# Filler matmuls on the TensorEngine during the opening parts of the attention stage

A Trainium2 kernel in raw Bass, reviewed for correctness before it was run.

## The reference

~~~python
import numpy as np
import jax
import jax.numpy as jnp
def _softmax(x, axis=-1):
    return jax.nn.softmax(x, axis=axis)
def _gelu(x):
    return jax.nn.gelu(x, approximate=True)
def _silu(x):
    return jax.nn.silu(x)
def _sigmoid(x):
    return jax.nn.sigmoid(x)
def _layernorm(x, axis=-1, eps=1e-05):
    m = jnp.mean(x, axis=axis, keepdims=True)
    v = jnp.var(x, axis=axis, keepdims=True)
    return (x - m) / jnp.sqrt(v + eps)
def _scatter_add(tgt, idx, src, axis=0):
    return tgt.at[idx].add(src)
def _segment_sum(src, seg, n):
    return jax.ops.segment_sum(src, seg, n)
kernel_name = 'mk_seq_postln_d1_jaxref_r4_68da40'
def setup_inputs(seed: int=0):
    np.random.seed(seed)
    _w = jnp.asarray
    def _L0_attn_setup():
        import jax, jax.numpy as jnp
        from jax import lax
        import numpy as np
        import math
        EMBED_DIM = 256
        NUM_HEADS = 16
        REDUCTION = 2
        key = jax.random.key(seed)
        ks = jax.random.split(key, 11)
        B, N, C = (2, 1024, EMBED_DIM)
        s = 1.0 / math.sqrt(C)
        return {'x': jax.random.normal(ks[0], (B, N, C), jnp.float32), 'q_w': jax.random.normal(ks[1], (C, C), jnp.float32) * s, 'q_b': jax.random.normal(ks[2], (C,), jnp.float32) * s, 'k_w': jax.random.normal(ks[3], (C, C), jnp.float32) * s, 'k_b': jax.random.normal(ks[4], (C,), jnp.float32) * s, 'v_w': jax.random.normal(ks[5], (C, C), jnp.float32) * s, 'v_b': jax.random.normal(ks[6], (C,), jnp.float32) * s, 'conv_w': jax.random.normal(ks[7], (C, 1, 3), jnp.float32) * 0.5, 'conv_b': jax.random.normal(ks[8], (C,), jnp.float32) * 0.1, 'out_w': jax.random.normal(ks[9], (C, C), jnp.float32) * s, 'out_b': jax.random.normal(ks[10], (C,), jnp.float32) * s}
    _L0_attn_in = _L0_attn_setup()
    def _L0_ffn_setup():
        import jax, jax.numpy as jnp
        import numpy as np
        B, S, H, F, G = (8, 512, 256, 1024, 128)
        EPS = 1e-05
        def _dequant(q, scales, g):
            K, N = q.shape
            w = (q.astype(jnp.float32) - 128.0).reshape(K // g, g, N) * scales[:, None, :]
            return w.reshape(K, N)
        key = jax.random.key(seed)
        ks = jax.random.split(key, 8)
        x = jax.random.normal(ks[0], (B, S, H), dtype=jnp.float32)
        ln_gamma = jnp.ones((H,), jnp.float32)
        ln_beta = jnp.zeros((H,), jnp.float32)
        fc1_q = jax.random.randint(ks[1], (H, F), 0, 64, dtype=jnp.int32)
        fc2_q = jax.random.randint(ks[2], (F, H), 0, 64, dtype=jnp.int32)
        fc1_scales = jax.random.uniform(ks[3], (H // G, F), jnp.float32) * 0.02 + 0.001
        fc2_scales = jax.random.uniform(ks[4], (F // G, H), jnp.float32) * 0.02 + 0.001
        fc1_bias = jax.random.normal(ks[5], (F,), jnp.float32) * 0.02
        fc2_bias = jax.random.normal(ks[6], (H,), jnp.float32) * 0.02
        return {'x': x, 'ln_gamma': ln_gamma, 'ln_beta': ln_beta, 'fc1_q': fc1_q, 'fc1_scales': fc1_scales, 'fc1_bias': fc1_bias, 'fc2_q': fc2_q, 'fc2_scales': fc2_scales, 'fc2_bias': fc2_bias}
    _L0_ffn_in = _L0_ffn_setup()
    _d = {'L0_attn_x': _L0_attn_in['x'], 'L0_attn_q_w': _L0_attn_in['q_w'], 'L0_attn_q_b': _L0_attn_in['q_b'], 'L0_attn_k_w': _L0_attn_in['k_w'], 'L0_attn_k_b': _L0_attn_in['k_b'], 'L0_attn_v_w': _L0_attn_in['v_w'], 'L0_attn_v_b': _L0_attn_in['v_b'], 'L0_attn_conv_w': _L0_attn_in['conv_w'], 'L0_attn_conv_b': _L0_attn_in['conv_b'], 'L0_attn_out_w': _L0_attn_in['out_w'], 'L0_attn_out_b': _L0_attn_in['out_b'], 'L0_ffn_ln_gamma': _L0_ffn_in['ln_gamma'], 'L0_ffn_ln_beta': _L0_ffn_in['ln_beta'], 'L0_ffn_fc1_q': _L0_ffn_in['fc1_q'], 'L0_ffn_fc1_scales': _L0_ffn_in['fc1_scales'], 'L0_ffn_fc1_bias': _L0_ffn_in['fc1_bias'], 'L0_ffn_fc2_q': _L0_ffn_in['fc2_q'], 'L0_ffn_fc2_scales': _L0_ffn_in['fc2_scales'], 'L0_ffn_fc2_bias': _L0_ffn_in['fc2_bias']}
    _x0 = _d['L0_attn_x']
    _d['L0_attn_x'] = jax.random.normal(jax.random.fold_in(jax.random.key(seed), 1), (8, 2048, 256), dtype=_x0.dtype)
    del _x0
    return _d
def reference(L0_attn_x, L0_attn_q_w, L0_attn_q_b, L0_attn_k_w, L0_attn_k_b, L0_attn_v_w, L0_attn_v_b, L0_attn_conv_w, L0_attn_conv_b, L0_attn_out_w, L0_attn_out_b, L0_ffn_ln_gamma, L0_ffn_ln_beta, L0_ffn_fc1_q, L0_ffn_fc1_scales, L0_ffn_fc1_bias, L0_ffn_fc2_q, L0_ffn_fc2_scales, L0_ffn_fc2_bias):
    def _L0_attn_ref(x, q_w, q_b, k_w, k_b, v_w, v_b, conv_w, conv_b, out_w, out_b):
        import jax, jax.numpy as jnp
        from jax import lax
        import numpy as np
        import math
        EMBED_DIM = 256
        NUM_HEADS = 16
        REDUCTION = 2
        B, N, C = x.shape
        H = NUM_HEADS
        D = C // H
        scale = 1.0 / math.sqrt(D)
        q = x @ q_w.T + q_b
        xd = jnp.transpose(x, (0, 2, 1))
        xd = lax.conv_general_dilated(xd, conv_w, window_strides=(REDUCTION,), padding=[(1, 1)], feature_group_count=C, dimension_numbers=('NCH', 'OIH', 'NCH'))
        xd = xd + conv_b[None, :, None]
        xd = jnp.transpose(xd, (0, 2, 1))
        k = xd @ k_w.T + k_b
        v = xd @ v_w.T + v_b
        Nk = k.shape[1]
        q = q.reshape(B, N, H, D).transpose(0, 2, 1, 3)
        k = k.reshape(B, Nk, H, D).transpose(0, 2, 1, 3)
        v = v.reshape(B, Nk, H, D).transpose(0, 2, 1, 3)
        att = jnp.einsum('bhnd,bhmd->bhnm', q, k) * scale
        att = jax.nn.softmax(att, axis=-1)
        out = jnp.einsum('bhnm,bhmd->bhnd', att, v)
        out = out.transpose(0, 2, 1, 3).reshape(B, N, C)
        return out @ out_w.T + out_b
    def _L0_ffn_ref(x, ln_gamma, ln_beta, fc1_q, fc1_scales, fc1_bias, fc2_q, fc2_scales, fc2_bias):
        import jax, jax.numpy as jnp
        import numpy as np
        B, S, H, F, G = (8, 512, 256, 1024, 128)
        EPS = 1e-05
        def _dequant(q, scales, g):
            K, N = q.shape
            w = (q.astype(jnp.float32) - 128.0).reshape(K // g, g, N) * scales[:, None, :]
            return w.reshape(K, N)
        residual = x
        mu = jnp.mean(x, axis=-1, keepdims=True)
        var = jnp.mean(jnp.square(x - mu), axis=-1, keepdims=True)
        h = (x - mu) * jax.lax.rsqrt(var + EPS) * ln_gamma + ln_beta
        hf = h.reshape(-1, H)
        w1 = _dequant(fc1_q, fc1_scales, G)
        y = hf @ w1 + fc1_bias
        y = jax.nn.silu(y)
        w2 = _dequant(fc2_q, fc2_scales, G)
        z = y @ w2 + fc2_bias
        return residual + 0.5 * z.reshape(residual.shape)
    x = L0_attn_x
    x = _layernorm(x + _L0_attn_ref(x, L0_attn_q_w, L0_attn_q_b, L0_attn_k_w, L0_attn_k_b, L0_attn_v_w, L0_attn_v_b, L0_attn_conv_w, L0_attn_conv_b, L0_attn_out_w, L0_attn_out_b), axis=-1)
    x = _layernorm(x + _L0_ffn_ref(x, L0_ffn_ln_gamma, L0_ffn_ln_beta, L0_ffn_fc1_q, L0_ffn_fc1_scales, L0_ffn_fc1_bias, L0_ffn_fc2_q, L0_ffn_fc2_scales, L0_ffn_fc2_bias), axis=-1)
    return x
_drawn_inputs = setup_inputs
def setup_inputs(seed=0):
    import zlib
    import numpy as np
    out = dict(_drawn_inputs(seed))
    spreads = {'L0_ffn_ln_gamma': (1.0, 0.2), 'L0_ffn_ln_beta': (0.0, 0.1)}
    factors = {'L0_attn_q_b': 26.569,
     'L0_attn_k_b': 200.0,
     'L0_attn_v_b': 3.293,
     'L0_attn_conv_b': 2.745,
     'L0_attn_out_b': 2.714,
     'L0_ffn_fc1_bias': 63.989,
     'L0_ffn_fc2_bias': 200.0}
    for name, (base, spread) in spreads.items():
        noise = np.random.default_rng([zlib.crc32(name.encode()), seed]).standard_normal(out[name].shape)
        drawn = base * np.exp(spread * noise) if base else spread * noise
        out[name] = jnp.asarray(drawn.astype(out[name].dtype))
    for name, factor in factors.items():
        out[name] = (out[name] * factor).astype(out[name].dtype)
    return out
~~~

## The kernel before

This version passed the check below.

Parts that the change does not touch are left out, as marked.

~~~python
from contextlib import ExitStack
import concourse.bass as bass
from concourse import mybir
F32 = mybir.dt.float32
F32R = mybir.dt.float32r
I32 = mybir.dt.int32
ALU = mybir.AluOpType
ACT = mybir.ActivationFunctionType
AX = mybir.AxisListType
P = 128
B, N, C = 8, 2048, 256
H, D = 16, 16
NK = N // 2
F = 1024
QB = 512
NB = B * N // QB
BPB = N // QB
CC = C // P
FC = F // P
TT = QB // P
KB = QB // 2
KT = NK // P
G = 4
HG = H // G
KROWS = 3 * D
HALF = P // 2
VC = 2 * D
DEN = NB * H // P
STEPS = G * KT
LEAD = 12
EARLY = 5
EPS = 1e-5
QB_C, KB_C, VB_C, CB_C, GA_C, BE_C, CW_C, B1_C = 0, 2, 4, 6, 8, 10, 12, 18
NCOLS = B1_C + FC
OB_R, B2_R, S1_R, S2_R = 0, C, 2 * C, 2 * C + CC * F
NROWS = S2_R + FC * C
def build_layer(nc, x, x_c, wq_t, wk_t, wv_t, wo_t, w1_q, w2_q, cols, rows, out):
    x_blk = x.rearrange("(n t p) c -> n p t c", t=TT, p=P)
    out_blk = out.rearrange("(n t p) c -> n p t c", t=TT, p=P)
    scratch = lambda name, shape: nc.dram_tensor(name, shape, F32, kind="Internal").ap()
    q_hi_d, q_lo_d = scratch("q_hi_d", [NB, C, QB]), scratch("q_lo_d", [NB, C, QB])
    k_hi_d, k_lo_d = scratch("k_hi_d", [B, C, NK]), scratch("k_lo_d", [B, C, NK])
    v_d = scratch("v_d", [B, P, G, KT * HG * D])
    x_cols = x_c.rearrange("b (c p) n -> b p c n", p=P)
    o_d = scratch("o_d", [NB, H, VC, QB])
# ... lines 46 to 48 left out
    with ExitStack() as whole:
        keep = lambda name, shape, dt=F32: whole.enter_context(nc.sbuf_tensor(name, shape, dt))
# ... lines 51 to 60 left out
        with ExitStack() as until_finish:
            room = lambda name, shape, dt=F32: until_finish.enter_context(nc.sbuf_tensor(name, shape, dt, side="right"))
            q_s = [room(f"q_s{g}", [P, 2, QB], F32R) for g in range(G)]
            k_s = [room(f"k_s{g}", [P, 2, NK], F32R) for g in range(G)]
            v_s = [room(f"v_s{g}", [P, KT, HG, VC]) for g in range(G)]
            q_loaded = [until_finish.enter_context(nc.semaphore(f"q_loaded{g}")) for g in range(G)]
            kv_loaded = [until_finish.enter_context(nc.semaphore(f"kv_loaded{g}")) for g in range(G)]
            w_int, w_s = room("w_int", [P, CC, F], I32), room("w_s", [P, CC, F])
            w1_f = room("w1_f", [P, CC, F])
            first_ps = [until_finish.enter_context(nc.psum_tensor(f"first_ps{i}", [P, 2, NK // 2], F32)) for i in range(2)]
            half_max = [room(f"half_max{i}", [P, 2, 2 * TT, 2]) for i in range(2)]
            first_mm, first_used = (until_finish.enter_context(nc.semaphore(n)) for n in ("first_mm", "first_used"))
            w_loaded = until_finish.enter_context(nc.semaphore("w_loaded"))
            with ExitStack() as until_attention:
                wq, wk, wv = (until_attention.enter_context(nc.sbuf_tensor(n, [P, CC, C], F32, side="right")) for n in ("wq", "wk", "wv"))
                project(nc, locals())
            two = range(2)
            mark = lambda name: whole.enter_context(nc.semaphore(name))
# ... lines 79 to 92 left out
def stage(nc):
    ctx = ExitStack()
    sb = lambda name, shape, dt=F32: ctx.enter_context(nc.sbuf_tensor(name, shape, dt))
    ps = lambda name, shape: ctx.enter_context(nc.psum_tensor(name, shape, F32))
    sem = lambda name: ctx.enter_context(nc.semaphore(name))
    return ctx, sb, ps, sem
def load_q(sp, e, n, g):
    for h in range(2):
        for r, src in enumerate((e["q_hi_d"], e["q_hi_d"], e["q_lo_d"])):
            heads = src[n][g * HG * D:(g + 1) * HG * D, :].rearrange("(a h d) t -> h d a t", h=2, d=D)
            at = h * HALF + r * D
            sp.dma_start(e["q_s"][g][at:at + D, :, :].bitcast(F32), heads[h]).then_inc(e["q_loaded"][g], 16)
def load_kv(sp, e, b, g):
    for h in range(2):
        for r, src in enumerate((e["k_hi_d"], e["k_lo_d"], e["k_hi_d"])):
            heads = src[b][g * HG * D:(g + 1) * HG * D, :].rearrange("(a h d) t -> h d a t", h=2, d=D)
            at = h * HALF + r * D
            sp.dma_start(e["k_s"][g][at:at + D, :, :].bitcast(F32), heads[h]).then_inc(e["kv_loaded"][g], 16)
    vs = e["v_d"][b][:, g, :].rearrange("p (a d) -> p a d", d=D)
    sp.dma_start(e["v_s"][g][:, :, :, :].rearrange("p t h c -> p (t h) c")[:, :, 0:D], vs).then_inc(e["kv_loaded"][g], 16)
def load_rows(sp, e, n, j):
    sp.dma_start(e["x_res"][j][:, :, :], e["x_blk"][n]).then_inc(e["in_loaded"][j], 16)
    for c in range(CC):
        heads = slice(c * P // D, (c + 1) * P // D)
        sp.dma_start(e["num"][j][:, c, :], e["o_d"][n][heads, 0:D, :]).then_inc(e["in_loaded"][j], 16)
def load_rden(sp, e, n, j):
    for c in range(CC):
        heads = slice(c * P // D, (c + 1) * P // D)
        each_row = e["rden_d"][n][heads, :].unsqueeze(1).to_broadcast([P // D, D, QB])
        sp.dma_start(e["rden"][j][:, c, :], each_row).then_inc(e["in_loaded"][j], 16)
# ... lines 123 to 133 left out
def project(nc, e):
    x_cols, col, wq, wk, wv, qb_scaled, v_s = (e[k] for k in ("x_cols", "col", "wq", "wk", "wv", "qb_scaled", "v_s"))
    q_hi_d, q_lo_d, k_hi_d, k_lo_d, v_d = (e[k] for k in ("q_hi_d", "q_lo_d", "k_hi_d", "k_lo_d", "v_d"))
    ident, wo, ob, b2_half, minus_half, k_s = (e[k] for k in ("ident", "wo", "ob", "b2_half", "minus_half", "k_s"))
    q_s, first_ps, half_max, first_mm, first_used, q_loaded, kv_loaded = (
        e[k] for k in ("q_s", "first_ps", "half_max", "first_mm", "first_used", "q_loaded", "kv_loaded"))
    ctx, sb, ps, sem = stage(nc)
    with ctx:
# ... lines 142 to 168 left out
        ST = 5 * 16
        CU = 2 * CC
# ... lines 171 to 178 left out
        def _(sp):
            def load(b, j):
                sp.dma_start(x_t[j][:, :, :], x_cols[b][:, :, j * QB:(j + 1) * QB]).then_inc(x_loaded[j], 16)
            def store(b, j):
# ... lines 183 to 189 left out
                sp.dma_start(by_row(q_lo_d[m]), q_lo[i][:, :, :].bitcast(F32)).then_inc(stored[i], 16)
                keys = slice(j * KB, (j + 1) * KB)
                sp.dma_start(by_row(k_hi_d[b])[:, :, keys], k_hi[i][:, :, :].bitcast(F32)).then_inc(stored[i], 16)
                sp.dma_start(by_row(k_lo_d[b])[:, :, keys], k_lo[i][:, :, :].bitcast(F32)).then_inc(stored[i], 16)
                tiles = slice(j * KB // P * HG * D, (j + 1) * KB // P * HG * D)
                sp.dma_start(v_d[b][:, :, tiles], v_f[i][:, :, :, :].rearrange("p g t x -> p g (t x)")).then_inc(stored[i], 16)
            sp.sem_inc(begun, 1)
# ... lines 197 to 236 left out
        def _(pe):
# ... lines 238 to 261 left out
            def bias_rows():
# ... lines 263 to 265 left out
                pe.wait_ge(q_up, CC * NB + CC)
                pe.matmul(bias_ps[:, 1, :], half[:, :], row[:, B2_R:B2_R + C], start=True, stop=True).then_inc(bias_up, 1)
                for c in range(CC):
                    pe.matmul(bias_ps[:, 0, :], vb_wide[:, c, :], wo[:, c, :], start=c == 0, stop=False)
                pe.matmul(bias_ps[:, 0, :], ones[0:1, :], row[:, OB_R:OB_R + C], start=False, stop=True).then_inc(bias_up, 1)
            pe.wait_ge(q_loaded[0], 6 * 16)
            pe.wait_ge(kv_loaded[0], 7 * 16)
            for part in range(EARLY):
                t, a = part // 2, part % 2
                for keys in two:
                    if part > 0:
                        pe.wait_ge(first_used, 2 * (part - 1) + keys + 1)
                    for h in two:
                        at = slice(h * HALF, h * HALF + KROWS)
                        last = pe.matmul(first_ps[keys][:, h, :], q_s[0][at, a, t * P:(t + 1) * P],
                                         k_s[0][at, a, keys * 512:(keys + 1) * 512], start=True, stop=True)
                    last.then_inc(first_mm, 1)
                if part == 0:
                    bias_rows()
            pe.sem_inc(first_used, 2)
# ... lines 286 to 306 left out
        def _(dve):
# ... lines 308 to 332 left out
                dve.wait_ge(stored[i], 1 + BPB * ST // 2 * b + ST * (j // 2))
                dve.wait_ge(q_up, CC * m + 2 * CC)
                dve.tensor_copy(q_hi[i][:, :, :], q_f[i][:, :, :]).then_inc(hi_up, 1)
                dve.wait_ge(k_up, 1 + CC * m + CC)
                dve.tensor_copy(k_hi[i][:, :, :], k_f[i][:, :, :]).then_inc(hi_up, 1)
            for g in range(G):
                dve.memset(v_s[g][:, :, :, :], 1.0).then_inc(ones_up, 1)
            dve.wait_ge(col_loaded, 16)
            dve.tensor_scalar(qb_scaled[:, :], col[:, QB_C:QB_C + CC], float(D) ** -0.5, None, ALU.mult).then_inc(qb_up, 1)
            dve.wait_ge(consts, 3)
            for c in range(CC):
                dve.tensor_scalar(vb_wide[:, c, :], ones[:, :], col[:, VB_C + c:VB_C + c + 1], None,
                                  ALU.mult).then_inc(vb_up, 1)
            convolve(0, 0)
            with dve.Fori(0, B - 1) as b:
                for j in range(BPB):
                    convolve(b + (j + 1) // BPB, (j + 1) % BPB)
                    upper_halves(b, j)
            for j in range(BPB):
                if j + 1 < BPB:
                    convolve(B - 1, j + 1)
                upper_halves(B - 1, j)
            for part in range(EARLY):
                t, a = part // 2, part % 2
                for keys in two:
                    dve.wait_ge(first_mm, 2 * part + keys + 1)
                    dve.reduce_max(half_max[0][:, :, a * TT + t, keys], first_ps[keys][:, :, :], AX.X).then_inc(first_used, 1)
            dve.wait_ge(bias_up, 2)
            dve.tensor_copy(b2_half[:, :, :], bias_ps[:, 1, :].unsqueeze(1).to_broadcast([P, TT, C]))
            dve.tensor_copy(ob[:, :, :], bias_ps[:, 0, :].unsqueeze(1).to_broadcast([P, TT, C]))
        @block.gpsimd
        def _(pool):
            pool.memset(ones[:, :], 1.0).then_inc(consts, 1)
            pool.memset(half[:, :], 0.5).then_inc(consts, 1)
            pool.memset(minus_half[:, :], -0.5).then_inc(consts, 1)
            pool.memset(ident[:, :], 0.0).then_inc(masked, 1)
            pool.wait_ge(masked, 1)
            pool.affine_select(out=ident[:, :], in_=ident[:, :], compare_op=ALU.not_equal, fill=1.0, base=0,
                               pattern=[[-1, P]], channel_multiplier=1).then_inc(masked, 1)
            pool.wait_ge(masked, 2)
            for g in range(G):
                for h in range(2):
                    pool.memset(k_s[g][h * HALF + 2 * D:(h + 1) * HALF, :, :].bitcast(F32), 1.0).then_inc(masked, 1)
            pool.wait_ge(masked, 2 + 2 * G)
            with pool.Fori(0, B) as b:
                for j in range(BPB):
                    m, i = BPB * b + j, j % 2
                    pool.wait_ge(stored[i], 1 + BPB * ST // 2 * b + ST * (j // 2))
                    pool.wait_ge(hi_up, 2 * m + 1)
                    pool.tensor_tensor(q_lo[i][:, :, :], q_f[i][:, :, :], q_hi[i][:, :, :].bitcast(F32),
                                       ALU.subtract).then_inc(lo_up, 1)
                    pool.wait_ge(hi_up, 2 * m + 2)
                    pool.tensor_tensor(k_lo[i][:, :, :], k_f[i][:, :, :], k_hi[i][:, :, :].bitcast(F32),
                                       ALU.subtract).then_inc(lo_up, 1)
def attention(nc, e):
    o_d, all_dens, all_rdens, ident, q_s, k_s, v_s, q_loaded, kv_loaded = (
        e[k] for k in ("o_d", "all_dens", "all_rdens", "ident", "q_s", "k_s", "v_s", "q_loaded", "kv_loaded"))
    x_res, num, rden, r1, x1, hid, h_hi, h_lo, shift, stats, mv, var_e, rstd, wo, ob, b2_half, minus_half = (
        e[k] for k in ("x_res", "num", "rden", "r1", "x1", "hid", "h_hi", "h_lo", "shift", "stats", "mv", "var_e", "rstd",
                       "wo", "ob", "b2_half", "minus_half"))
    in_loaded, st, pw, shifted, attn_up, xob_up, proj_mm, r1_up, x1_up, x1b_up, hid_up, ht_mm, hhi_up, hlo_up = (
        e[k] for k in ("in_loaded", "st", "pw", "shifted", "attn_up", "xob_up", "proj_mm", "r1_up", "x1_up", "x1b_up",
                       "hid_up", "ht_mm", "hhi_up", "hlo_up"))
    col, b1, w_int, w_s, w1_f, w_loaded = (e[k] for k in ("col", "b1", "w_int", "w_s", "w1_f", "w_loaded"))
    w1_hi, w1_lo, w2_hi, w2_lo = (e[k] for k in ("w1_hi", "w1_lo", "w2_hi", "w2_lo"))
    first_ps, half_max, first_mm, first_used = (e[k] for k in ("first_ps", "half_max", "first_mm", "first_used"))
    ctx, sb, ps, sem = stage(nc)
    with ctx:
        two, groups = range(2), range(G)
        RING = 3
        probs = [sb(f"probs{i}", [P, HG, QB]) for i in two]
        neg_max = [sb(f"neg_max{i}", [P, TT * HG]) for i in two]
        max_row = [sb(f"max_row{i}", [TT * HG, P], F32R) for i in two]
        o_sb = [sb(f"o_sb{i}", [P, QB]) for i in two]
        dens = [sb(f"dens{k}", [P, QB]) for k in range(DEN - 1)]
        score_ps = [ps(f"score_ps{i}", [P, QB]) for i in range(RING)]
        pv_ps = ps("pv_ps", [P, QB])
        m_loaded = [sem(f"m_loaded{g}") for g in groups]
        o_stored = [sem(f"o_stored{i}") for i in two]
        maxed, turned, row_up = (sem(n) for n in ("maxed", "max_turned", "row_up"))
        scored, exped, pv_done, o_up = (sem(n) for n in ("scored", "exped", "pv_done", "o_up"))
        den_loaded, rden_up, rden_stored = sem("early_den_loaded"), sem("early_rden_up"), sem("early_rden_stored")
        begun = sem("sp_begun2")
        w_up, w_used, b1_mm, b1_up = sem("w_up"), sem("w_used"), sem("b1_mm"), sem("b1_up")
        QL, KVL, ML, OS = 6 * 16, 7 * 16, 2 * 16, 16
        half_rows = range(2)
        LD = (1 + 2 * CC) * 16
        ROWS_AT = STEPS - 7
        warm = sb("warm", [P, 1])
        FIRSTS = 2 * STEPS * NB
        TURN = (2 * KT - LEAD) % KT
        AFTER = TURN + 2
        def bank(s, u):
            return score_ps[(4 * s + u + (s - AFTER + KT) // KT) % RING]
        assert (4 * STEPS + G) % RING == 0
        block = ctx.enter_context(nc.Block())
        @block.sync
        def _(sp):
            def load_max(n, g):
                sp.wait_ge(row_up, 1 + G * n + g + 1)
                sp.wait_ge(begun, 1)
                for h in half_rows:
                    at = h * HALF + KROWS
                    row = q_s[g][at:at + 1, :, :].rearrange("p a (t q) -> p (a t) q", t=TT)
                    sp.dma_start(row.bitcast(F32), max_row[g % 2][h * 2 * TT:(h + 1) * 2 * TT, :].bitcast(F32))\
                        .then_inc(m_loaded[g], 16)
            def one_block(n, refill, next_kv):
                for g in groups:
                    if g + 1 < G:
                        load_max(n, g + 1)
                    elif refill:
                        load_max(n + 1, 0)
                    if refill:
                        if next_kv is None:
                            sp.wait_ge(scored, 4 * (STEPS * n + KT * (g + 1)))
                        else:
                            sp.wait_ge(pv_done, STEPS * n + KT * (g + 1) + 2)
                            sp.wait_ge(begun, 1)
                            load_kv(sp, e, next_kv, g)
                            sp.wait_ge(kv_loaded[g], KVL * (next_kv + 1))
                        sp.wait_ge(begun, 1)
                        load_q(sp, e, n + 1, g)
                    if not refill and g == G - 2:
                        sp.wait_ge(rden_up, 1)
                        sp.dma_start(all_rdens[0], dens[0][:, :]).then_inc(rden_stored, 16)
                        sp.wait_ge(rden_stored, 16)
                        for i in two:
                            load_rden(sp, e, i, i)
                    sp.wait_ge(o_up, 1 + G * n + g + 1)
                    sp.wait_ge(begun, 1)
                    heads = o_d[n][g * HG:(g + 1) * HG, :, :].rearrange("h c t -> (h c) t")
                    sp.dma_start(heads, o_sb[g % 2][:, :]).then_inc(o_stored[g % 2], 16)
            sp.sem_inc(begun, 1)
            for given in (*o_stored, *m_loaded, o_up, row_up, ht_mm, hlo_up, r1_up, x1b_up, hid_up):
                sp.sem_inc(given, 1)
            load_max(0, 0)
            for g in groups[2:]:
                load_kv(sp, e, 0, g)
                load_q(sp, e, 0, g)
            with sp.Fori(0, B - 1) as b:
                for j in range(BPB):
                    one_block(BPB * b + j, True, b + 1 if j == BPB - 1 else None)
            for j in range(BPB - 1):
                one_block(BPB * (B - 1) + j, True, None)
            for i in two:
                sp.wait_ge(o_stored[i], 1 + OS * (DEN - 1) * P // H * G // 2)
            for k in range(DEN - 1):
                sp.dma_start(dens[k][:, :], all_dens[k]).then_inc(den_loaded, 16)
            for i in two:
                load_rows(sp, e, i, i)
            one_block(NB - 1, False, None)
            sp.wait_ge(rden_up, DEN - 1)
            for k in range(1, DEN - 1):
                sp.dma_start(all_rdens[k], dens[k][:, :]).then_inc(rden_stored, 16)
            sp.wait_ge(rden_stored, 16 * (DEN - 1))
            for i in two:
                sp.wait_ge(o_stored[i], 1 + OS * NB * G // 2)
        @block.tensor
        def _(pe):
            def first(n, part, u):
                g, r = part // KT % G, part % KT
                n1 = n + part // STEPS
                keys, h = u // 2, u % 2
                if r == 0 and u == 0:
                    pe.wait_ge(q_loaded[g], QL * (n1 + 1))
                    if isinstance(n1, int) and n1 == 0:
                        pe.wait_ge(kv_loaded[g], KVL)
                t, a = r // 2, r % 2
                if h == 0:
                    pe.wait_ge(first_used, 2 * (STEPS * n + part) + keys + 1)
                at = slice(h * HALF, h * HALF + KROWS)
                done = pe.matmul(first_ps[keys][:, h, :], q_s[g][at, a, t * P:(t + 1) * P],
                                 k_s[g][at, a, keys * 512:(keys + 1) * 512], start=True, stop=True)
                if h == 1:
                    done.then_inc(first_mm, 1)
            def turn_max(n, s):
                g = (s - TURN) // KT + 1
                pe.wait_ge(maxed, G * n + g + 1)
                if s > 0:
                    pe.wait_ge(exped, 4 * (STEPS * n + s + 1) + 2 + RING)
                pe.transpose(bank(s + 1, 4)[0:TT * HG, 0:P], neg_max[g % 2][:, :], ident[:, :]).then_inc(turned, 1)
            def score(n, s, u, more):
                n, s = (n + 1, 0) if s == STEPS else (n, s)
                g, t, a, h = s // KT, s % KT, u // 2, u % 2
                if t == 0 and u == 0:
                    pe.wait_ge(m_loaded[g], 1 + ML * (n + 1))
                behind_turn = t == AFTER
                if behind_turn and u == 2 and (more or s + KT - 2 < STEPS):
                    pe.wait_ge(row_up, 1 + G * n + g + 2)
                near = behind_turn and u < 2
                pe.wait_ge(exped, 4 * (STEPS * n + s) + u + 1 + near)
                at = slice(h * HALF, h * HALF + KROWS + 1)
                pe.matmul(bank(s, u)[:, :], k_s[g][at, a, t * P:(t + 1) * P],
                          q_s[g][at, a, :], start=True, stop=True).then_inc(scored, 1)
            def weigh(n, s):
                g, t = s // KT, s % KT
                if t == 0:
                    pe.wait_ge(o_up, 1 + G * n + g)
                pe.wait_ge(exped, 4 * (STEPS * n + s + 1) + RING)
                for h in range(HG):
                    last = pe.matmul(pv_ps[h * VC:(h + 1) * VC, :], v_s[g][:, t, h, :], probs[s % 2][:, h, :],
                                     start=t == 0, stop=t == KT - 1)
                last.then_inc(pv_done, 1)
            def again(s, keys):
                if s == STEPS - LEAD and keys == 0:
                    pe.wait_ge(first_used, FIRSTS + 2)
                for h in range(2):
                    at = slice(h * HALF, h * HALF + KROWS)
                    pe.matmul(first_ps[1][:, h, :], q_s[G - 1][at, 0, 0:P], k_s[G - 1][at, 0, keys * 512:(keys + 1) * 512],
                              start=True, stop=True)
            def first_rows(t):
                if t == 0:
                    pe.wait_ge(attn_up, 1)
                    pe.wait_ge(first_used, FIRSTS + 1)
                for c in range(CC):
                    last = pe.matmul(first_ps[0][:, t // 2, t % 2 * C:(t % 2 + 1) * C], num[0][:, c, t * P:(t + 1) * P],
                                     wo[:, c, :], start=c == 0, stop=c == CC - 1)
                if t % 2:
                    last.then_inc(proj_mm, 1)
            def hidden_bias():
                pe.wait_ge(w_used, 1)
                pe.wait_ge(first_used, FIRSTS + 2)
                for f in range(FC):
                    for c in range(CC):
                        last = pe.matmul(first_ps[1][:, 0, f:f + 1], w1_f[:, c, f * P:(f + 1) * P],
                                         col[:, BE_C + c:BE_C + c + 1], start=c == 0, stop=c == CC - 1)
                last.then_inc(b1_mm, 1)
            def first_hidden():
                pe.wait_ge(b1_up, 1)
                pe.wait_ge(hid_up, 1 + TT)
                for c in range(CC):
                    for t in range(TT):
                        last = pe.transpose(first_ps[1][:, c, t * P:(t + 1) * P], hid[:, t, c * P:(c + 1) * P], ident[:, :])
                    last.then_inc(ht_mm, 1)
            def one_block(n, more):
                for s in range(STEPS):
                    ahead = more or s + LEAD < STEPS
                    follow = more or s + 1 < STEPS
                    if follow:
                        score(n, s + 1, 0, more)
                        score(n, s + 1, 1, more)
                    if ahead:
                        first(n, s + LEAD, 0)
                        first(n, s + LEAD, 1)
                    else:
                        again(s, 0)
                    if follow:
                        score(n, s + 1, 2, more)
                    if ahead:
                        first(n, s + LEAD, 2)
                        first(n, s + LEAD, 3)
                    else:
                        again(s, 1)
                    if follow:
                        score(n, s + 1, 3, more)
                    weigh(n, s)
                    if s % KT == TURN and (more or s + KT < STEPS):
                        turn_max(n, s)
                    if not more and ROWS_AT <= s < ROWS_AT + TT:
                        first_rows(s - ROWS_AT)
            pe.sem_inc(exped, RING)
            for part in range(EARLY, LEAD):
                for u in range(4):
                    first(0, part, u)
                if part - LEAD == TURN - KT:
                    turn_max(0, part - LEAD)
            for u in range(4):
                score(0, 0, u, True)
            with pe.Fori(0, NB - 1) as n:
                one_block(n, True)
            one_block(NB - 1, False)
            hidden_bias()
            first_hidden()
        @block.scalar
        def _(act):
            def exps(n, s):
                n, s = (n + 1, 0) if s == STEPS else (n, s)
                k = STEPS * n + s
                act.wait_ge(pv_done, k + 1)
                for u in range(HG):
                    act.wait_ge(scored, 4 * k + u + 1)
                    nc.scalar.activation(probs[s % 2][:, u, :], bank(s, u)[:, :], ACT.Exp).then_inc(exped, 1)
            def one_block(n, more):
                for s in range(STEPS):
                    if more or s + 1 < STEPS:
                        exps(n, s + 1)
                    if s % KT == KT - 1:
                        g = s // KT
                        act.wait_ge(o_stored[g % 2], 1 + OS * 2 * n + OS * (g // 2))
                        act.wait_ge(pv_done, STEPS * n + s + 1 + 2)
                        nc.scalar.activation(o_sb[g % 2][:, :], pv_ps[:, :], ACT.Copy).then_inc(o_up, 1)
            act.sem_inc(pv_done, 2)
            exps(0, 0)
            with act.Fori(0, NB - 1) as n:
                one_block(n, True)
            one_block(NB - 1, False)
            act.wait_ge(shifted[1], 1)
            for t in range(TT):
                nc.scalar.activation(hid[:, t, :], x1[:, t, :], ACT.Identity, bias=shift[1][:, t:t + 1],
                                     scale=rstd[1][:, t:t + 1]).then_inc(hid_up, 1)
            for c in range(CC):
                act.wait_ge(ht_mm, 1 + c + 1)
                nc.scalar.activation(h_hi[:, c, :], first_ps[1][:, c, :], ACT.Copy).then_inc(hhi_up, 1)
            nc.scalar.activation(warm[:, :], ident[:, 0:1], ACT.Silu)
        @block.vector
        def _(dve):
            def maxima(n, part):
                g, r = part // KT % G, part % KT
                t, a = r // 2, r % 2
                for keys in half_rows:
                    dve.wait_ge(first_mm, 2 * (STEPS * n + part) + keys + 1)
                    dve.reduce_max(half_max[g % 2][:, :, a * TT + t, keys], first_ps[keys][:, :, :], AX.X)\
                        .then_inc(first_used, 1)
                if r == KT - 1:
                    dve.wait_ge(first_used, 2 * (STEPS * n + part + 1) + 2)
                    halves = half_max[g % 2][:, :, :, :].rearrange("p h c k -> p (h c) k")
                    dve.tensor_reduce(neg_max[g % 2][:, :], halves, AX.X, ALU.max, negate=True)\
                        .then_inc(maxed, 1)
            def rows(n, s):
                g = (s - TURN) // KT + 1
                n, g = (n + 1, 0) if g == G else (n, g)
                slot, full = (g - 2, n + 1) if g >= 2 else (g + 2, n)
                dve.wait_ge(m_loaded[slot], 1 + ML * full)
                dve.wait_ge(turned, G * n + g + 1)
                dve.tensor_copy(max_row[g % 2][:, :], bank(s + 1, 4)[0:TT * HG, 0:P]).then_inc(row_up, 1)
            def first_statistics(k, src):
                for t in range(TT):
                    dve.bn_stats(stats[k][:, t, :], src[:, t, :]).then_inc(st[k], 1)
                dve.drain()
                for t in range(TT):
                    dve.bn_aggr(mv[k][:, t, :], stats[k][:, t, :]).then_inc(st[k], 1)
                dve.wait_ge(st[k], 2 * TT)
                dve.tensor_scalar(var_e[k][:, :], mv[k][:, :, 1], EPS, None, ALU.add).then_inc(st[k], 1)
            def one_block(n, more):
                for s in range(STEPS):
                    if more or s + LEAD < STEPS:
                        maxima(n, s + LEAD)
                    if s % KT == TURN and (more or s + KT < STEPS):
                        rows(n, s)
            for part in range(EARLY, LEAD):
                maxima(0, part)
                if part - LEAD == TURN - KT:
                    rows(0, part - LEAD)
            with dve.Fori(0, NB - 1) as n:
                one_block(n, True)
            one_block(NB - 1, False)
            dve.wait_ge(den_loaded, 16 * (DEN - 1))
            for k in range(DEN - 1):
                dve.reciprocal(dens[k][:, :], dens[k][:, :]).then_inc(rden_up, 1)
            dve.wait_ge(xob_up, 1)
            for a in two:
                dve.wait_ge(proj_mm, a + 1)
                dve.tensor_tensor(r1[:, 2 * a:2 * a + 2, :], first_ps[0][:, a, :].rearrange("p (t c) -> p t c", c=C),
                                  x_res[0][:, 2 * a:2 * a + 2, :], ALU.add).then_inc(r1_up, 1)
            dve.wait_ge(r1_up, 1 + 2)
            first_statistics(0, r1)
            dve.wait_ge(pw[0], 1)
            for t in range(TT):
                dve.tensor_scalar(x1[:, t, :], r1[:, t, :], mv[0][:, t, 0:1], rstd[0][:, t:t + 1],
                                  ALU.subtract, ALU.mult).then_inc(x1_up, 1)
# ... lines 693 to 704 left out
        def _(pool):
# ... lines 706 to 725 left out
            FH = FC // CC
# ... lines 727 to 738 left out
            for c in range(CC):
                pool.wait_ge(w_up, 7 * CC + c + 1)
                half = slice(c * FH, (c + 1) * FH)
                pool.tensor_tensor(w2_lo[:, half, :].rearrange("p a n -> p (a n)"), w_s[:, c, :],
                                   w2_hi[:, half, :].rearrange("p a n -> p (a n)").bitcast(F32), ALU.subtract).then_inc(w_up, 1)
# ... lines 744 to 752 left out
def finish(nc, e):
# ... lines 754 to 763 left out
    with ctx:
        two = range(2)
        RING = FC
        UNROLL = 4
        r3 = sb("r3", [P, TT, C])
        x1_b2 = [e["x1_b2_0"]] + [sb(f"x1_b2_{i}", [P, TT, C]) for i in range(1, UNROLL)]
        act_f = [sb(f"act_f{i}", [P, QB]) for i in range(RING)]
        a_hi = [sb(f"a_hi{i}", [P, FC, QB], F32R) for i in two]
        a_lo = [sb(f"a_lo{i}", [P, FC, QB], F32R) for i in two]
# ... lines 773 to 784 left out
        LD = (1 + 2 * CC) * 16
        SN = 2 * TT + 1
        LAST = NB + 1
        TURNS = (NB - 4) // UNROLL
# ... lines 789 to 832 left out
        def _(pe):
# ... lines 834 to 849 left out
            def fc1(n, f):
                if f == 0:
                    pe.wait_ge(hlo_up, 1 + CC * n + CC)
                pe.wait_ge(act_up, FC * n + f + 1)
                cut = slice(f * P, (f + 1) * P)
                pairs = [(w, h, c) for c in range(CC) for w, h in ((w1_hi, h_hi), (w1_lo, h_hi), (w1_hi, h_lo))]
                for i, (w, h, c) in enumerate(pairs):
                    last = pe.matmul(fc1_ps[f % 2][:, :], w[:, c, cut], h[:, c, :], start=i == 0,
                                     stop=i == len(pairs) - 1)
                last.then_inc(fc1_mm, 1)
            def fc2(n, j, part):
                if part == 0:
                    pe.wait_ge(alo_up, FC * n + FC + RING)
                    pe.wait_ge(r3_up, 1 + 2 * n)
                t, half = part // 2, part % 2
                cut = slice(t * P, (t + 1) * P)
                for f in range(half * FC // 2, (half + 1) * FC // 2):
                    for i, (a, w) in enumerate(((a_hi, w2_hi), (a_hi, w2_lo), (a_lo, w2_hi))):
                        last = pe.matmul(fc2_ps[t // 2][:, t % 2, :], a[j][:, f, cut], w[:, f, :],
                                         start=f == 0 and i == 0, stop=f == FC - 1 and i == 2)
                if part % 4 == 3:
                    last.then_inc(fc2_mm, 1)
            def body(r):
                n = r.n
                for f in range(FC):
# ... lines 875 to 880 left out
                    if r.has(-1):
                        for part in {FC - 2: (), FC - 1: (FC - 2, FC - 1)}.get(f, (f,)):
                            fc2(n - 1, r.buf(-1), part)
            pe.sem_inc(fc1_mm, 1)
            pe.sem_inc(fc2_mm, 3)
            rounds(pe, body)
        @block.scalar
        def _(act):
# ... lines 889 to 893 left out
            def silu(n, f):
                act.wait_ge(alo_up, FC * n + f + 1)
                act.wait_ge(fc1_mm, 1 + FC * n + f + 1)
                nc.scalar.activation(act_f[f % RING][:, :], fc1_ps[f % 2][:, :], ACT.Silu,
                                     bias=b1[:, f:f + 1]).then_inc(act_up, 1)
            def normalise(n, k, src, dst, up):
# ... lines 900 to 920 left out
        def _(dve):
# ... lines 922 to 957 left out
            def upper(n, j, f):
                if f == 0:
                    dve.wait_ge(fc2_mm, 2 * n + 1)
                dve.wait_ge(act_up, FC * n + f + 3)
                dve.tensor_copy(a_hi[j][:, f, :], act_f[f % RING][:, :]).then_inc(ahi_up, 1)
            def body(r):
                n = r.n
# ... lines 965 to 993 left out
                tile(7)
            dve.sem_inc(alo_up, RING)
            dve.sem_inc(r3_up, 1)
            def last_rden():
# ... lines 998 to 1001 left out
        def _(pool):
# ... lines 1003 to 1005 left out
            def lower(n, j, f):
                pool.wait_ge(ahi_up, FC * n + f + 1)
                pool.tensor_tensor(a_lo[j][:, f, :], act_f[f % RING][:, :], a_hi[j][:, f, :].bitcast(F32), ALU.subtract)\
                    .then_inc(alo_up, 1)
            def body(r):
# ... lines 1011 to 1037 left out
def kernel(L0_attn_x, L0_attn_q_w, L0_attn_q_b, L0_attn_k_w, L0_attn_k_b, L0_attn_v_w, L0_attn_v_b, L0_attn_conv_w,
# ... lines 1039 to 1061 left out
    args = {k: nc.dram_tensor(k + "_in", v.shape, mybir.dt.from_np(v.dtype), kind="ExternalInput").ap()
            for k, v in arrays.items()}
    out = nc.dram_tensor("y_out_d", (B * N, C), F32, kind="ExternalOutput").ap()
# ... lines 1065 to 1068 left out
~~~

## The change

The attention stage opens with parts 5 to 11 of the row-maximum pass, where TensorE waits on VectorE's `reduce_max` before each pair of score matmuls. The change adds a helper `beside`, which issues two extra matmuls after each pair so that the array stays busy and its clock stays up before the main loop. Their results go to the two score banks that the early max transpose does not use. Those banks hold nothing yet and are overwritten by the first real scores. `bank_of_turn` computes the bank to avoid from the same formula as `bank`.

~~~diff
--- before.py
+++ after.py
@@ -424,8 +424,9 @@
         AFTER = TURN + 2
         def bank(s, u):
             return score_ps[(4 * s + u + (s - AFTER + KT) // KT) % RING]
         assert (4 * STEPS + G) % RING == 0
+        bank_of_turn = (4 * (TURN - KT + 1) + 4 + (TURN - KT + 1 - AFTER + KT) // KT) % RING
         block = ctx.enter_context(nc.Block())
         @block.sync
         def _(sp):
             def load_max(n, g):
@@ -539,8 +540,13 @@
                 for h in range(2):
                     at = slice(h * HALF, h * HALF + KROWS)
                     pe.matmul(first_ps[1][:, h, :], q_s[G - 1][at, 0, 0:P], k_s[G - 1][at, 0, keys * 512:(keys + 1) * 512],
                               start=True, stop=True)
+            def beside(part, keys):
+                for h in range(2):
+                    at = slice(h * HALF, h * HALF + KROWS)
+                    pe.matmul(score_ps[(bank_of_turn + 1 + h) % RING][:, :], q_s[0][at, 0, 0:P],
+                              k_s[0][at, 0, keys * 512:(keys + 1) * 512], start=True, stop=True)
             def first_rows(t):
                 if t == 0:
                     pe.wait_ge(attn_up, 1)
                     pe.wait_ge(first_used, FIRSTS + 1)
@@ -593,8 +599,10 @@
             pe.sem_inc(exped, RING)
             for part in range(EARLY, LEAD):
                 for u in range(4):
                     first(0, part, u)
+                    if u % 2:
+                        beside(part, u // 2)
                 if part - LEAD == TURN - KT:
                     turn_max(0, part - LEAD)
             for u in range(4):
                 score(0, 0, u, True)
~~~

## The check

The check is the build for the chip, then a run in the instruction-level simulator with its race detector on. The run must end, and the outputs must be finite and agree with the reference within bounds. The ways it can end:

A. it passes
B. a data race: two accesses to the same memory (SBUF, PSUM or DRAM) that nothing orders, a PSUM bank conflict among them
C. a semaphore race: a wait that different increments can meet, or an increment or clear that is not ordered with a wait and can change what the wait sees
D. deadlock or hang: instructions wait on each other for ever, whether the build finds the cycle, the simulator stops, or the run times out
E. NaN or inf turns up in an output or on the way
F. wrong values: finite, but they differ from the reference by more than the check allows
G. a read of memory that was never written or still holds another tile's data, or an access out of bounds
H. the build refuses the kernel: no space, an operand or instruction that the hardware rules do not allow, or a check of the builder such as low-precision accumulation
I. the chip stops the program with an error

## The review, before the run

**Which banks are written.** The constants are KT=8, LEAD=12, TURN=4, AFTER=6 and RING=3. The prologue calls `turn_max(0, part - LEAD)` at part 8, so s=-4, and it writes `bank(-3, 4)`. That index is (-12 + 4 + (-1)//8) % 3 = -9 % 3 = 0. `bank_of_turn` evaluates the same expression and is 0. `beside` therefore writes `score_ps[1]` for h=0 and `score_ps[2]` for h=1.

**Other users of banks 1 and 2.**
- VectorE's `rows(0, -4)` reads only bank 0, so the fillers of parts 8 to 11 never meet that read.
- ScalarE reads bank 1 or 2 only after `act.wait_ge(scored, 4 * k + u + 1)`. The fillers do not increment `scored`, and all of them precede `score(0, 0, u, True)` in TensorE order.
- `score(0, 0, 0..3)` use banks 0, 1, 2, 0. They overwrite the filler values with `start=True`, so nothing stale survives.
- Each `score_ps` tile is 512 fp32, one whole bank. No accumulation group is open in banks 1 or 2.

**Same-engine rewrite across row tiles.** The last filler in bank 1 uses rows 0–47 (h=0), while `score(0, 0, 1)` uses rows 64–112 (h=1). Bank 2 has the reverse. No semaphore separates the two writes. The Trainium skill's PSUM page warns that different row tiles must not write one bank at the same time. Its TensorE page says matmuls start and finish in program order.

Here `score(0, 0, 0)` sits between them on the row tile the bank-1 filler used, so that filler has streamed out before `score(0, 0, 1)` starts. The passing kernel already relies on in-order completion across row tiles: `first` increments `first_mm` only for h=1, and VectorE then reads both banks.

**Memory left by `project`.** The fillers write banks 1 and 2 earlier than anything did before. `first(0, 5, 0)` waits for `first_used` ≥ 11. With the 2 added by TensorE, that means nine VectorE reductions. This point precedes VectorE's `bias_ps` copies in `project`, which carry no increment.

Only the boundary between the two blocks can order those copies before the fillers of part 5. The passing kernel already has such a boundary: `ident`, `ob` and the reused SBUF of `probs` and `neg_max` are used in `attention` with no wait of their own. This is the place that deserves the least trust.

**Operands.**
- `q_s[0]` and `k_s[0]` were waited for by TensorE in `project` (`q_loaded[0]`, `kv_loaded[0]`). Rows 0–47 and 64–111 are fully loaded, so there is no uninitialised read.
- `load_max(0, 0)` may now write `q_s[0]` rows 48 and 112 while fillers read. The partitions are disjoint, because `at` ends at `h * HALF + KROWS`. The six DMAs of `load_q` already rely on the same separation by partition.
- The refill of `q_s[0]` waits for `scored` ≥ 32, and the refill of `k_s[0]` waits for `pv_done`. Both counts come from TensorE instructions after every filler.

**Semaphores.** `beside` contains no wait and no increment, so all counts are unchanged and no new cycle can form. `first_mm` still rises once per `first` pair, and `exped` still starts at RING.

**Build.** Operand shapes and F32R dtypes match `again`: a [48,128] stationary operand, a [48,512] moving operand and a [128,512] fp32 output. No memory is allocated. The indices are plain Python integers within 0..2.

**Numerics.** No filler result is read, so the outputs are those of the passing version.

Chances: A 92%, B 4%, C 1%, D 0.5%, E 0.5%, F 0.5%, G 0.5%, H 0.5%, I 0.5%.

Forecast: A

## The result

The version failed with a data race.

~~~text
PsumBankConflict: PSUM bank conflict (core 0): PE WRITE(score_ps1) and the earlier PE WRITE(score_ps1) both use PSUM bank 5, partitions 0-31, and nothing orders them: the earlier instruction is PE instruction #464 and engine PE is only synchronized with PE instructions through #455. PSUM collision: two Tensor Engine matmuls from different row tiles (stationary operands at SBUF partitions 0 and 64, tiling mode 64x128) write the same PSUM bank quadrant (partitions 0-127 and 0-127) without ordering. The PE array runs different row tiles of one tiling mode concurrently; on trn2 this is NRT error 1004 (PSUM_COLLISION) at 4 or more fp32 columns per matmul and silently wrong sums at 1-2 columns. Order the two with a semaphore wait, or put them on different banks. (neuron-cc's scheduler fences such pairs, in a pass concourse does not run; Tile serializes the accesses to each PSUM bank.)
Prior Instruction I-2083 :  PE Matmult out=[dt.float32@score_ps1_set:[[512, 128], [1, 512]]] in=[dt.float32r@k_s0_set+512:[[2048, 48], [1, 512]], dt.float32r@q_s0_set:[[1024, 48], [1, 128]]] start_tensor_calc=True stop_tensor_calc=True tile_size=(64, 128) tile_position=(0, 0) 
Current Instruction I-2089 :  PE Matmult wait:S[exped]>=2 out=[dt.float32@score_ps1_set:[[512, 128], [1, 512]]] in=[dt.float32r@q_s0_set+65536:[[1024, 49], [1, 512]], dt.float32r@k_s0_set+131072:[[2048, 49], [1, 128]]] start_tensor_calc=True stop_tensor_calc=True tile_size=(64, 128) tile_position=(64, 0)  update:S[scored]++1
~~~

## The repair

A later version passed the same check. Against the failing version:

~~~diff
--- before.py
+++ after.py
@@ -407,18 +407,19 @@
         dens = [sb(f"dens{k}", [P, QB]) for k in range(DEN - 1)]
         score_ps = [ps(f"score_ps{i}", [P, QB]) for i in range(RING)]
         pv_ps = ps("pv_ps", [P, QB])
         m_loaded = [sem(f"m_loaded{g}") for g in groups]
         o_stored = [sem(f"o_stored{i}") for i in two]
         maxed, turned, row_up = (sem(n) for n in ("maxed", "max_turned", "row_up"))
         scored, exped, pv_done, o_up = (sem(n) for n in ("scored", "exped", "pv_done", "o_up"))
         den_loaded, rden_up, rden_stored = sem("early_den_loaded"), sem("early_rden_up"), sem("early_rden_stored")
         begun = sem("sp_begun2")
+        beside_mm = sem("beside_mm")
         w_up, w_used, b1_mm, b1_up = sem("w_up"), sem("w_used"), sem("b1_mm"), sem("b1_up")
         QL, KVL, ML, OS = 6 * 16, 7 * 16, 2 * 16, 16
         half_rows = range(2)
         LD = (1 + 2 * CC) * 16
         ROWS_AT = STEPS - 7
         warm = sb("warm", [P, 1])
         FIRSTS = 2 * STEPS * NB
         TURN = (2 * KT - LEAD) % KT
         AFTER = TURN + 2
@@ -539,19 +540,19 @@
                     pe.wait_ge(first_used, FIRSTS + 2)
                 for h in range(2):
                     at = slice(h * HALF, h * HALF + KROWS)
                     pe.matmul(first_ps[1][:, h, :], q_s[G - 1][at, 0, 0:P], k_s[G - 1][at, 0, keys * 512:(keys + 1) * 512],
                               start=True, stop=True)
             def beside(part, keys):
                 for h in range(2):
                     at = slice(h * HALF, h * HALF + KROWS)
                     pe.matmul(score_ps[(bank_of_turn + 1 + h) % RING][:, :], q_s[0][at, 0, 0:P],
-                              k_s[0][at, 0, keys * 512:(keys + 1) * 512], start=True, stop=True)
+                              k_s[0][at, 0, keys * 512:(keys + 1) * 512], start=True, stop=True).then_inc(beside_mm, 1)
             def first_rows(t):
                 if t == 0:
                     pe.wait_ge(attn_up, 1)
                     pe.wait_ge(first_used, FIRSTS + 1)
                 for c in range(CC):
                     last = pe.matmul(first_ps[0][:, t // 2, t % 2 * C:(t % 2 + 1) * C], num[0][:, c, t * P:(t + 1) * P],
                                      wo[:, c, :], start=c == 0, stop=c == CC - 1)
                 if t % 2:
                     last.then_inc(proj_mm, 1)
@@ -598,18 +599,19 @@
                         first_rows(s - ROWS_AT)
             pe.sem_inc(exped, RING)
             for part in range(EARLY, LEAD):
                 for u in range(4):
                     first(0, part, u)
                     if u % 2:
                         beside(part, u // 2)
                 if part - LEAD == TURN - KT:
                     turn_max(0, part - LEAD)
+            pe.wait_ge(beside_mm, 4 * (LEAD - EARLY))
             for u in range(4):
                 score(0, 0, u, True)
             with pe.Fori(0, NB - 1) as n:
                 one_block(n, True)
             one_block(NB - 1, False)
             hidden_bias()
             first_hidden()
         @block.scalar
         def _(act):
~~~

## Which parts matter

Each of these was run through the same check:

- only the part of the repair at lines 416 to 416 (from `w_up, w_used, b1_mm, b1_up = sem("w_up"), sem("w_used"), sem("b1_mm"),`) of the failing version: failed with a data race, as before
- the repair without its part at lines 548 to 548 (from `k_s[0][at, 0, keys * 512:(keys + 1) * 512], start=True, stop=True)`) of the failing version: deadlocked ("DeadlockException: Deadlock detected! / simulate(): machine quiescent with 10 timeline(s) still parked — deadlock: /   core 0 I-1149: parked on SemWait { wait: SyncWait { sync_type: semaphore, id: 166, ant_name: Some("row_up"), wait_mode: sem_ge_reg, wait_value: None, wait_reg: Some("SP_tmp_1146") }, receive_overhead_ns: 0 }")
- the repair without its part at lines 607 to 607 (from `for u in range(4):`) of the failing version: failed with a data race, as before

## Why

**The fault.** The two matmuls in `beside` write `score_ps[(bank_of_turn + 1 + h) % RING]` with stationary rows taken from `h * HALF`, and they carry no increment. `bank_of_turn` is 0. So h=0 writes `score_ps1` from row tile 0, and h=1 writes `score_ps2` from row tile 64.

The next writer of `score_ps1` is `score(0, 0, 1)`. `bank(0, 1)` is (0 + 1 + 2//8) % 3 = 1, and u=1 gives h=1, which is row tile 64. The message shows this pair: a prior write at `tile_position=(0, 0)` and a current one at `tile_position=(64, 0)` with `wait:S[exped]>=2`.

**Why no wait orders them.** `exped` starts with `pe.sem_inc(exped, RING)`, so TensorE itself has already met a wait for 2. That wait says nothing about any matmul. `score(0, 0, 0)` also waits on `m_loaded[0]`. That leads back through `row_up` and `turned` to the transpose of part 8 and no later.

The latest useful wait is in `first(0, 11, 2)`, for `first_used` >= 24. It is met by VectorE's reduction of part 10, keys=1, which followed the `first_mm` increment of `first(0, 10, 3)`.

Counting TensorE matmuls onward, with `first(0, 10, 3)` as #455:
- #456 and #457 are `beside(10, 1)`.
- #458 and #459 are `first(0, 11, 0)` and `first(0, 11, 1)`.
- #460 and #461 are `beside(11, 0)`.
- #462 and #463 are `first(0, 11, 2)` and `first(0, 11, 3)`.
- #464 is the h=0 matmul of `beside(11, 1)`.

This matches "instruction #464" and "only synchronized with PE instructions through #455". It also matches the `+512` offset on `k_s0`, which is keys=1. Because #464 follows the last `first_mm` increment before the scores, no wait that TensorE passes before `score(0, 0, 1)` can report its completion. The one increment between the two, of `scored` by `score(0, 0, 0)`, is not waited for there.

`score_ps2` holds the mirrored pair: an h=1 filler, then `score(0, 0, 2)` with h=0 and a wait for `exped` >= 3, also met by the initial credit. The run stopped before reaching it.

**The repair.** Three parts work together:
- `beside_mm = sem("beside_mm")` only declares the semaphore. Alone it left the race as before.
- `.then_inc(beside_mm, 1)` marks the completion of each filler. Without the wait, the race remained.
- `pe.wait_ge(beside_mm, 4 * (LEAD - EARLY))` holds TensorE until all fillers are done. There are 7 parts x 2 keys x 2 halves = 28 increments, equal to 4 * (12 - 5).

With the wait but no increments, the run deadlocked. In TensorE's code the fillers come first, then the wait, then `score` and the main loop. Nothing increments `beside_mm`, so TensorE stays at the wait and never reaches `first(0, 12, ...)`. VectorE's loop waits on `first_mm` for those parts and never runs `rows(0, 4)`. `row_up` therefore stays at 2. The sync engine, in its loop at `load_max(0, 1)`, needs 3, and this is the parked `row_up` wait that the tool prints. TensorE's own parking is read from the code, since the printed line does not show it.

The repair cures the fault. The increment sits on the matmul itself, so the wait covers its PSUM write as well as its issue. Both banks are covered.

Swapping the two banks in `beside`, so that filler and first score share a row tile, would also remove this kind of pair (not run).

**Not settled.** The runs do not show whether the two writes would overlap in time on hardware.

## On a chip

It can do harm: by the Trainium skill's page "PSUM — Partial Sum Buffer", two TensorE writes from different row tiles of one tiling mode into one bank and quadrant at the same time raise error 1004 at 4 or more fp32 columns, and these matmuls write 512. Whether it would strike in a given execution is not shown, because `score(0, 0, 0)` and its `m_loaded[0]` wait stand between the two writes.

## The review in hindsight

The review found the exact pair and then dismissed it: "that filler has streamed out before `score(0, 0, 1)` starts". It took a matmul that has streamed its columns in for one whose writes have landed. In-order start and completion do not keep two writes from being in flight together. The tensor-engine page it cited for that order also says that row tiles run concurrently and that the drain of one matmul overlaps the next. The PSUM rule it had just cited asks software for synchronisation, and issue order is not that.

The precedent it leaned on, `first` incrementing `first_mm` only for h=1, does not fit. `first_ps[keys][:, 0, :]` and `first_ps[keys][:, 1, :]` are different banks of 512 fp32, so the two row tiles never share one. Where `first` writes a bank again, it keeps the same row tile and waits on `first_used`.

The review also noted that "`exped` still starts at RING" without drawing the consequence. With a credit of 3, the `exped` waits of `score(0, 0, 0)` to `score(0, 0, 2)` order no matmul, and `beside` has no increment that anyone could wait for. That was enough to answer B. It gave the place of least trust to the boundary between blocks, where the run raised no complaint.

## What to carry to other kernels

When matmuls are added that write a PSUM bank, find the matmuls into that bank before and after them, not only the next, and compare, pair by pair, the partitions where their stationary operands start. If the row tiles differ within one tiling mode and the two writes share a bank quadrant, program order on TensorE is not enough: look for an explicit drain between the two, or for a wait before the later matmul that the earlier one's completion must satisfy, and for the increment that feeds it. A wait that is met by an initial credit does not show that any work issued after the credit has finished, so trace each wait back to the instruction that really satisfies it.
